# A change to a kernel

A Trainium2 kernel in raw Bass. Each change is traced through the code before it is run; then its result is given, and at the end why.

## The inputs

The reference program's inputs, by name, type and shape:

~~~text
x: float32 [64, 64, 1024]
cond_512: float32 [64, 128]
L0_cond_weights: float32 [4, 64, 64, 3]
L0_cond_biases: float32 [4, 64]
L0_cond_mod_w: float32 [4, 64, 128]
L0_cond_mod_b: float32 [4, 64]
L1_cond_weights: float32 [4, 64, 64, 3]
L1_cond_biases: float32 [4, 64]
L1_cond_mod_w: float32 [4, 64, 128]
L1_cond_mod_b: float32 [4, 64]
L2_cond_weights: float32 [4, 64, 64, 3]
L2_cond_biases: float32 [4, 64]
L2_cond_mod_w: float32 [4, 64, 128]
L2_cond_mod_b: float32 [4, 64]
L3_cond_weights: float32 [4, 64, 64, 3]
L3_cond_biases: float32 [4, 64]
L3_cond_mod_w: float32 [4, 64, 128]
L3_cond_mod_b: float32 [4, 64]
~~~

## The kernel

This version passes the check below. Parts that the changes do not touch are left out, as marked.

~~~python
from contextlib import ExitStack
import numpy as np
import concourse.bass as bass
from concourse import mybir
F32 = mybir.dt.float32
F32R = mybir.dt.float32r
ALU = mybir.AluOpType
ACT = mybir.ActivationFunctionType
IDENT = ACT.Identity
NB, C, L, SD = 64, 64, 1024, 128
NBLK, NLAY, K = 4, 4, 3
NL = NBLK * NLAY
SCALE = 1.0 / float(np.sqrt(C * K ** 2))
EPS = 1e-8
M = L // 2
XW = M + 1
ZPAD = 2
GS = 8
NG = NB // GS
NR = 3
QS = 4
STEPS = [(p % NG, p // NG) for p in range(NG * NBLK)]
NS = len(STEPS)
NN = NS * GS
NQ = NN // QS
# ... lines 26 to 43 stand in the diff
NY, NO, NS_ = 8, 3, 8
YT, OT, ST = 0, NY * C, (NY + NO) * C
NSET = NS_ * C
HEAD = NB + 2 * NL + C
SMALL = HEAD + 7 * K + (8 + 3) * K
LT = {2: 0, 0: 1, 3: 2}
NJ = 7
RJ = slice(1, 6)
ALLBLUR = [1, 6, 15, 20, 15, 6, 1]
ZP, OP, VG, EP = 0, 2, 4, 6
LEFT, RIGHT = 0, 1
Z_L, Z_R2, Z_R1 = 0, 1, 2
Y_IN, Y_R2, Y_R1, Y_OUT, Y_RX = 0, 1, 2, 3, 4
P_R2, P_R1, P_L, Q_R2, Q_R1, Q_L, B_L, B_R = range(8)
S_R2, S_R1, S_OUT, S_L, S_R = range(5)
ENDS = ((0, 1), (M - 2, M - 1), (M - 1, M))
def blur_table():
    t = np.zeros((2 * C, NJ * K), np.float32)
    for half in range(2):
# ... lines 63 to 83 left out
def build(nc, x, ends, pack, taps, w3in, small, sets, out):
    ctx = ExitStack()
    with ctx:
# ... lines 87 to 90 left out
        ps = ctx.enter_context(nc.psum_tensor("ps", [128, 8, 512], F32))
        pk = sb("pk", [128, NBLK, WALL])
        w3f = sb("w3f", [128, NBLK, 2, C])
# ... lines 94 to 105 left out
        names = ["S0", "T1", "bz", "bx", "E1", "E2", "D3", "ub", "sbb", "c3"]
        tab = {n: sb(f"t_{n}", [128, NBLK, NB]) for n in names}
        Bk = sb("Bk", [128, NBLK + 1, NB])
# ... lines 109 to 131 left out
        wts = sb("wts", [C, 3, C])
        LC = NLAY * C
# ... lines 134 to 136 left out
        wsq = xcols(0, LC * K)[0:C].rearrange("p (l t c) -> p l t c", l=NLAY, t=K)
        wsum = wsq[:, :, 0, :]
        ssq = xcols(LC * K, LC)[0:C].rearrange("p (l b) -> p l b", l=NLAY)
        sall, dall, var, tmp = (xcols(LC * K + (1 + i) * LC, LC).rearrange("p (l b) -> p l b", l=NLAY) for i in range(4))
        bv = xcols(LC * (K + 5), 3 * NB)[0:C].rearrange("p (i b) -> p i b", i=3)
# ... lines 142 to 148 left out
        mwT = pk[:, :, OFF_MW:OFF_W1T].rearrange("p k (l c) -> p k l c", l=NLAY)
# ... lines 150 to 158 left out
        s = {n: sem(f"s_{n}") for n in [
            "c_small", "w3in",
            "w2hi", "w0hi", "wl", "w2l", "w0l", "rp", "rf", "rhi", "rl", "rt", "rdd", "S0", "wsq", "w1t", "w2f", "wa2", "wa", "coef", "w0f", "wb", "w3rest",
            "ws", "wts", "Sp", "sq", "Dp", "var", "rcp", "var0", "sqrt", "e2", "warm",
            "Sp2", "sall", "wsq2", "sq2", "Dp2", "Dp01",
            "bv1", "bp1", "bv2", "bp2", "tabs",
# ... lines 165 to 168 left out
            "xend", "xr", "xg", "zE", "zv", "ze", "yE", "yv", "ye", "sE", "sv", "se", "oE", "ov", "en",
            "eap",
            "dve_set", "chp"]}
        s_pack = [sem(f"s_pack{k}") for k in range(NBLK)]
        s_taps = [sem(f"s_taps{k}") for k in range(NBLK)]
        s_sets = [sem(f"s_sets{k}") for k in range(NBLK)]
# ... lines 175 to 195 left out
        def edge_at(n):
            for k in range(NBLK):
                i = n - k * NB - (EDGE_SLOT if k else FIRST_EDGES)
                if i in EDGE_STEPS:
                    return k, EDGE_STEPS.index(i)
            return None, None
        def ends_at(n):
            for k in range(NBLK):
                if n == (k * NB + GATHER if k else FIRST_EDGES - 3):
                    return k
            return None
        def finished_at(n):
            first = (NBLK - 1) * NB
            start = first + EDGE_SLOT + EDGE_STEPS[-1] + 1
            done, at = [], first
            for i in range(start, n + 1):
                done = list(range(at, min(at + 4, i - 1, NN)))
                at += len(done)
            return done
        def loads_at(n):
            last = (NBLK - 1) * NB + NR * GS
            for m in (n + 10, n + 13):
                if m % GS == 0 and NR * GS <= m < NN and (m >= last) == (m == n + 10):
                    return range(m, m + GS, 2)
# ... lines 220 to 229 stand in the diff
            return at + ([(k + 1, BUILD[i])] if i in BUILD and k + 1 < NBLK else [])
        def sets_at(n):
            k, i = n // NB, n % NB
            if n == max(BUILD_FIRST) + 1:
                return 0
            return k + 1 if i == max(BUILD) + 1 and k + 1 < NBLK else None
        block = ctx.enter_context(nc.Block())
        @block.sync
        def _(sp):
            def load(n):
                p, use = pair_of(n)
                st, k, b, sl = where(n)
                if use > 1:
                    sp.wait_ge(s_out[p], 32 * (use - 1))
                    if where(n - NR * GS)[1] < NBLK - 1:
                        sp.wait_ge(s["xr"], st - NR + 1)
                if k >= 1:
                    q, made = pair_of(n - NB)
                    sp.wait_ge(s_out[q], 32 * made)
                src = out if k else x
                sp.dma_start(X[:, sl:sl + 2, :], src[b:b + 2].rearrange("b p m -> p b m")).then_inc(s_in[p], 16)
            def store(n):
                p, use = pair_of(n)
                st, k, b, sl = where(n)
                if k < NBLK - 1:
# ... lines 255 to 286 left out
            for k in range(1, NBLK):
# ... lines 288 to 291 left out
            for n in range(NN + 4):
                if n < NN and sets_at(n) is not None:
                    k = sets_at(n)
                    sp.wait_ge(s["eto"], k + 1)
                    sp.dma_start(pk[:, k, ST:ST + NSET], sets[k]).then_inc(s_sets[k], 16)
                if 1 <= n <= (NBLK - 1) * NB:
                    store(n - 1)
                for m in finished_at(n):
                    store(m)
                for m in loads_at(n):
                    load(m)
            for n in range(NN - NR * GS, NN, 2):
                p, use = pair_of(n)
                sp.wait_ge(s_out[p], 32 * use)
            sp.wait_ge(s["olast"], 16)
        @block.tensor
        def _(pe):
            fl = ps[:, EP:EP + 2, :].rearrange("p k n -> p (k n)")
            def twice(at, n, a, b, first=True, last=True):
                for h in range(2):
                    m = pe.matmul(fl[h * C:(h + 1) * C, at:at + n], a, b, start=first, stop=last, skip_group_check=True)
                return m
            def setup(k, stage):
# ... lines 315 to 333 stand in the diff
                    pe.wait_ge(s["wts"], k + 1)
                    m = pe.matmul(fl[0:C, 0:NB], wts[:, LT[2], :], bv[:, 0, :], start=True, stop=True, skip_group_check=True)
                    if k >= 1:
                        m = twice(NB, NB, wts[:, LT[0], :], bv[:, 2, :])
# ... lines 338 to 344 stand in the diff
                    m = twice(l * NB, NB, mwT[:, 0, l, :], styleT)
                return m
            def first_demod(layers):
                for l in layers:
                    for t in range(K):
                        m = twice(512 + l * NB, NB, wsq[:, 3 if l == 1 else LT[l], t, :], ssq[:, l, :], t == 0, t == K - 1)
                return m
            def idle_products(count):
                for _ in range(count):
                    pe.matmul(ps[:, OP + 1, 0:256], zl[1][:, ZPAD:ZPAD + 128], zl[1][:, ZPAD:ZPAD + 256], start=True, stop=True,
                              skip_group_check=True)
            pe.wait_ge(s["idle"], 1)
            idle_products(11)
            pe.wait_ge(s["c_small"], 16)
            twice(2 * NB, NB, mw2first, styleT).then_inc(s["Sp2"], 1)
            pe.wait_ge(s["wsq2"], 1)
            pe.wait_ge(s["sq2"], 1)
            first_demod((2,)).then_inc(s["Dp2"], 1)
            pe.wait_ge(s_pack[0], 16)
            first_styles((3, 1, 0)).then_inc(s["Sp"], 1)
            idle_products(10)
            pe.wait_ge(s["wsq"], 1)
            pe.wait_ge(s["sq"], 1)
# ... lines 368 to 448 left out
            def g_products(q):
# ... lines 450 to 453 left out
                seen = set()
                for jw, o, at, bank, both in g_pairs():
                    if both:
                        add(at, h[:, jw:jw + 2, :], vh[:, o, :, :], first=bank not in seen)
                        add(at, l[:, jw:jw + 2, :], vh[:, o, :, :])
                        seen.add(bank)
                pe.wait_ge(s["vl"], q + 1)
                for jw, o, at, bank, both in g_pairs():
                    if both:
                        add(at, h[:, jw:jw + 2, :], vl[:, o, :, :])
                if k == 0:
                    if q == 0:
                        pe.wait_ge(s["rdd"], 64)
                else:
                    pe.wait_ge(s["rt"], k)
                for jw, o, at, bank, both in g_pairs():
                    if not both:
                        add(at, d[:, jw:jw + 2, :], vh[:, o + 1, :, :], first=bank not in seen)
                        m = add(at, dl[:, jw:jw + 2, :], vh[:, o + 1, :, :])
# ... lines 473 to 479 stand in the diff
                    return ps[rows, bank, slot * NB:(slot + n) * NB]
# ... lines 481 to 493 stand in the diff
                        mm(at(EP + 1, to, 1, top), yt[:, k, slot, :], ze[:, of, :], first, last)
                        mm(at(EP + 1, to, 1, low), yt[:, k, slot + 1, :], ze[:, of, :], first, last)
                    mm(at(EP + 1, Y_RX, 1, top), yt[:, k, 6, :], ze[:, Z_R1, :], True, True)
                    mm(at(EP + 1, Y_RX, 1, low), yt[:, k, 1, :], ze[:, Z_R1, :], True, False)
                    mm(at(EP + 1, Y_IN, 1, top), yt[:, k, 2, :], ze[:, Z_L, :], True, True)
                    mm(at(EP + 1, Y_RX, 1, low), yt[:, k, 5, :], ze[:, Z_R2, :], False, True).then_inc(s["yE"], 1)
# ... lines 500 to 505 stand in the diff
                    mm(at(EP, S_R), st_[:, k, 6:8, :], ye[:, B_R, :], True, True).then_inc(s["sE"], 1)
                else:
                    pe.wait_ge(s["se"], k + 1)
                    pe.wait_ge(s["eto"], k + 1)
                    mm(at(EP + 1, LEFT, 1, top), ot[:, k, 0, :], se[:, S_L, :], True, True)
                    mm(at(EP + 1, LEFT, 1, low), ot[:, k, 0, :], se[:, S_OUT, :], True, False)
                    mm(at(EP + 1, RIGHT, 1, top), ot[:, k, 0, :], se[:, S_R2, :], True, False)
                    mm(at(EP + 1, LEFT, 1, low), ot[:, k, 1, :], se[:, S_L, :], False, True)
                    mm(at(EP + 1, RIGHT, 1, top), ot[:, k, 1, :], se[:, S_R1, :], False, True)
                    mm(at(EP + 1, RIGHT, 1, low), ot[:, k, 2, :], se[:, S_R, :], True, True).then_inc(s["oE"], 1)
            v_products(0)
            conv0(0)
            g_products(0)
            conv0(1)
            pe.wait_ge(s["z0"], 1)
            for n in range(NN):
                if n == 0:
                    convg(n)
                elif n + 1 < NN:
                    conv0(n + 1)
# ... lines 526 to 544 stand in the diff
                    v_products(v_at(n))
        @block.scalar
        def _(act):
            act.dma_start(pk[0:C, 0, OFF_WT:OFF_WT + K * C], taps[0, 0:C, 0:K * C]).then_inc(s["wa2"], 16)
            act.dma_start(pk[:, 0, OFF_W1T:OFF_W2], pack[0, :, OFF_W1T:OFF_W2]).then_inc(s["w1t"], 16)
            act.dma_start(pk[:, 0, 0:OFF_W1T], pack[0, :, 0:OFF_W1T]).then_inc(s_pack[0], 16)
            def squares(k):
                act.activation(wsq[:, 0:3], wT[:, k], ACT.Square)
                act.activation(wsq[:, 3], w1T[0:C, k], ACT.Square).then_inc(s["wsq"], 1)
            def w2hi(k):
                if k >= NW:
                    act.wait_ge(s["V"], (k - NW + 1) * NB // QS)
                act.activation(w2h[:, k % NW], w2f[:, k], ACT.Copy)
                for h in range(2):
                    ins = act.activation(w2d[h * C:(h + 1) * C, k % NW], w2f[0:C, k], ACT.Copy)
                ins.then_inc(s["w2hi"], 1)
            def w0hi(k):
                if k >= NW:
                    act.wait_ge(s["conv0"], (k - NW + 1) * NB)
# ... lines 564 to 581 left out
            def setup(k, stage):
                if stage == SQUARES:
                    act.wait_ge(s_pack[k], 16)
                    act.wait_ge(s_taps[k], 16)
                    act.wait_ge(s["Dp"], k)
                    squares(k)
                    w2hi(k)
                    w0hi(k)
                elif stage == RECIP:
                    root(slice(0, NLAY), k + NPART)
                elif stage == SPLIT_W:
                    rhi(k)
                    rdouble(k)
# ... lines 595 to 598 left out
                    p, use = pair_of(n)
                    act.wait_ge(s_in[p], 16 * use)
                else:
                    act.wait_ge(s["eap"], applied(st))
                if n >= 3:
                    act.wait_ge(s["conv0"], n - 2)
                act.activation(xh[n % 3][:, 0:XW], X[:, sl, :], ACT.Copy, scale=tab["S0"][:, k, b:b + 1]) \
                    .then_inc(s["xhi"], 1)
            def zhi(n):
                st, k, b, sl = where(n)
                act.wait_ge(s["conv0"], n + 1)
                if k:
                    act.wait_ge(s["bv2"], k + 1)
                else:
                    act.wait_ge(s["bx0"], 1)
                if n >= 2:
                    act.wait_ge(s["convg"], n - 1)
                act.activation(zh[n % 2][:, ZPAD:ZPAD + M], ps[:, ZP + n % 2, :], IDENT,
                               bias=tab["bx"][:, k, b:b + 1]).then_inc(s["zhi"], 1)
# ... lines 618 to 623 stand in the diff
                if q >= 1:
                    act.wait_ge(s["V"], q)
                act.activation(w3h[:, :, :, :], w3q[:, :, :, :], ACT.Copy).then_inc(s["w3h"], 1)
            def vhi(q):
                act.wait_ge(s["vf"], q + 1)
                if q >= 1:
                    act.wait_ge(s["G"], q)
                act.activation(vh[:, 0:2, :, :], vf[:, 0:2, :, :], ACT.Copy).then_inc(s["vh"], 1)
                act.activation(vh[0:C, 2:4, :, :], vf[0:C, 1:3, :, :], ACT.Copy).then_inc(s["vh2"], 1)
            def ghi(h):
                act.wait_ge(s["gp"], h // 2 + 1)
                if h >= 3:
                    act.wait_ge(s["convg"], 2 * (h - 2))
                src, dst = gp[:, 2 * (h % 2):2 * (h % 2) + 2, :, :], gh[h % 3]
                act.activation(dst[:, :, 0:8:2, :], src, ACT.Copy).then_inc(s["gh"], 1)
                act.activation(dst[C:128, :, 1:8:2, :], src[0:C], ACT.Copy)
                act.activation(dst[0:C, :, 1:6:2, :], src[C:128, :, 1:4, :], ACT.Copy).then_inc(s["ghs"], 1)
            def ghi_first(i):
                act.wait_ge(s["gp0"], i + 1)
# ... lines 643 to 649 left out
            act.activation(wsq[:, LT[2]], wT[:, 0, LT[2]], ACT.Square).then_inc(s["wsq2"], 1)
            act.wait_ge(s["c_small"], 16)
            act.wait_ge(s["Sp2"], 1)
            act.activation(ssq[:, 2, :], ps[0:C, EP, 2 * NB:3 * NB], ACT.Square, bias=vec[0:C, 2:3]).then_inc(s["sq2"], 1)
# ... lines 654 to 661 left out
            act.activation(ssq[:, 0:2, :], sall[0:C, 0:2], ACT.Square)
            act.activation(ssq[:, 3, :], sall[0:C, 3], ACT.Square).then_inc(s["sq"], 1)
# ... lines 664 to 670 left out
            for layers in (PARTS[1], PARTS[2]):
                act.activation(var[:, layers, :], ps[:, EP + 1, layers.start * NB:layers.stop * NB]
# ... lines 673 to 694 left out
            for n in range(2, NN):
# ... lines 696 to 699 left out
                for half in range(2):
                    if n - 1 - half >= 0 and g_at(n - 1 - half) is not None:
                        ghi(2 * g_at(n - 1 - half) + half)
                if v_at(n - 1) is not None:
                    vhi(v_at(n - 1))
                k, stages = setup_at(n)
                for stage in stages:
                    setup(k, stage)
                if v_at(n + 1) is not None:
                    w3hi(v_at(n + 1))
                if where(n)[1] == NBLK - 1:
                    xb(n)
        @block.vector
        def _(dve):
            chain = [0]
            def link(ins):
                chain[0] += 1
                ins.then_inc(s["dve_set"], 1)
                dve.wait_ge(s["dve_set"], chain[0])
            def bc(a, n):
                return a.unsqueeze(2).broadcast_to([a.shape[0], a.shape[1], n])
            fl = ps[:, EP:EP + 2, :].rearrange("p k n -> p (k n)")
            def recip(l, count):
                if count > NPART:
                    dve.wait_ge(s["var"], count - NPART)
                dve.reciprocal(tmp[:, l, :], var[:, l, :]).then_inc(s["rcp"], 1)
            def styles(k):
                dve.tensor_copy(tab["S0"][:, k, :], sall[:, 0, :]).then_inc(s["S0"], 1)
            def newton(l, count):
                dve.wait_ge(s["sqrt"], count)
                a, b, c = tmp[:, l, :], dall[:, l, :], var[:, l, :]
                link(dve.scalar_tensor_tensor(a, b, -0.5 * SCALE, b, ALU.mult, ALU.mult))
                link(dve.tensor_tensor(a, a, c, ALU.mult))
                link(dve.scalar_tensor_tensor(b, a, 1.5 * SCALE, b, ALU.add, ALU.mult))
            def setup(k, stage):
                T = {n: t[:, k, :] for n, t in tab.items()}
                mb, bi = vec[:, 4 * k:4 * k + 4], [vec[:, NL + 4 * k + l:NL + 4 * k + l + 1] for l in range(NLAY)]
                def ch(a):
                    return a.broadcast_to([128, NB])
                if stage == SQUARES:
                    dve.wait_ge(s["wsq"], k + 1)
                    link(dve.tensor_tensor(wsum, wsq[:, :, 0, :], wsq[:, :, 1, :], ALU.add))
                    dve.tensor_tensor(wsum, wsum, wsq[:, :, 2, :], ALU.add).then_inc(s["ws"], 1)
                elif stage == STYLE:
                    dve.wait_ge(s["Sp"], k + 1)
                    link(dve.tensor_tensor(sall, fl[:, 0:4 * NB].rearrange("p (l b) -> p l b", l=NLAY), bc(mb, NB), ALU.add))
                    dve.tensor_tensor(ssq, sall[0:C], sall[0:C], ALU.mult).then_inc(s["sq"], 1)
# ... lines 747 to 753 stand in the diff
                elif stage == NEWTON:
                    newton(slice(0, NLAY), k + NPART)
                    dve.tensor_tensor(T["E2"], sall[:, 3, :], dall[:, 2, :], ALU.mult).then_inc(s["e2"], 1)
                elif stage == TABLES:
                    link(dve.scalar_tensor_tensor(tmp[:, 0, :], var[:, 0, :], 1.0 / (SCALE * SCALE), dall[:, 0, :],
                                                  ALU.mult, ALU.mult))
                    dve.tensor_tensor(T["T1"], dall[:, 0, :], dall[:, 1, :], ALU.mult)
                    dve.tensor_tensor(T["E1"], sall[:, 2, :], sall[:, 1, :], ALU.mult)
                    link(dve.tensor_tensor(T["bz"], tmp[:, 0, :], ch(bi[0]), ALU.mult))
                    dve.tensor_copy(T["D3"], dall[:, 3, :])
                    link(dve.scalar_tensor_tensor(T["ub"], sall[:, 2, :], 2.0, ch(bi[1]), ALU.mult, ALU.mult))
                    dve.tensor_tensor(T["sbb"], sall[:, 3, :], ch(bi[2]), ALU.mult)
                    dve.tensor_tensor(bv[:, 2, :], sall[0:C, 0, :], Bk[0:C, k, :], ALU.mult)
                    dve.tensor_copy(bv[:, 0, :], T["ub"][0:C]).then_inc(s["bv1"], 1)
                elif stage in (R_TAP0, R_TAP1, R_TAP2):
                    t = stage - R_TAP0
                    w = w1T[:, k, t, :].unsqueeze(1).broadcast_to([128, 5, C])
                    link(dve.tensor_tensor(rf[min(t, 1)][:, RJ], w, bc(coef.rearrange("p (j t) -> p j t", t=K)[:, RJ, t], C),
                                           ALU.mult))
                    if t == 1:
                        link(dve.tensor_tensor(rf[0][:, RJ], rf[0][:, RJ], rf[1][:, RJ], ALU.add))
                    elif t == 2:
                        dve.tensor_tensor(rf[0][:, RJ], rf[0][:, RJ], rf[1][:, RJ], ALU.add).then_inc(s["rf"], 1)
                elif stage == SPLIT_W:
                    dve.wait_ge(s["w2hi"], k + 1)
                    dve.wait_ge(s["w0hi"], k + 1)
                    dve.tensor_tensor(w0l[:, k % NW], w0f[:, k], w0h[:, k % NW].bitcast(F32), ALU.subtract).then_inc(s["w0l"], 1)
                    dve.tensor_tensor(w2l[:, k % NW], w2f[:, k], w2h[:, k % NW].bitcast(F32), ALU.subtract).then_inc(s["w2l"], 1)
                    for h in range(2):
                        ins = dve.tensor_tensor(w2dl[h * C:(h + 1) * C, k % NW], w2f[0:C, k], w2h[0:C, k % NW].bitcast(F32), ALU.subtract)
                    ins.then_inc(s["wl"], 1)
                elif stage == SPLIT_R:
                    dve.wait_ge(s["rhi"], k + 1)
                    dve.tensor_tensor(rl[:, k % NW, RJ], rf[0][:, RJ], rh[:, k % NW, RJ].bitcast(F32), ALU.subtract).then_inc(s["rl"], 1)
                    for h in range(2):
                        ins = dve.tensor_tensor(rdl[h * C:(h + 1) * C, k % NW, RJ], rf[0][0:C, RJ],
                                                rh[0:C, k % NW, RJ].bitcast(F32), ALU.subtract)
                    ins.then_inc(s["rt"], 1)
                elif stage == BIAS_U:
                    dve.wait_ge(s["bp1"], k + 1)
                    if k >= 1:
                        dve.tensor_tensor(T["bx"], fl[:, NB:2 * NB], T["bz"], ALU.add)
                    link(dve.tensor_tensor(bv[:, 1, :], fl[0:C, 0:NB], T["E2"][0:C], ALU.mult))
# ... lines 797 to 803 stand in the diff
            dve.memset(zl[1][:, ZPAD:ZPAD + 256].bitcast(F32), 0.0).then_inc(s["idle"], 1)
            dve.memset(Bk[:, 0, :], 0.0)
            link(dve.memset(eps[:, :], EPS))
            def xlo(n):
                st, k, b, sl = where(n)
                dve.wait_ge(s["xhi"], n + 1)
                dve.scalar_tensor_tensor(xl[n % 3][:, 0:XW], X[:, sl, :], tab["S0"][:, k, b:b + 1],
                                         xh[n % 3][:, 0:XW].bitcast(F32), ALU.mult, ALU.subtract).then_inc(s["xlo"], 1)
            def zlo(n):
                st, k, b, sl = where(n)
                dve.wait_ge(s["zhi"], n + 1)
                dve.scalar_tensor_tensor(zl[n % 2][:, ZPAD:ZPAD + M], ps[:, ZP + n % 2, :], tab["bx"][:, k, b:b + 1],
                                         zh[n % 2][:, ZPAD:ZPAD + M].bitcast(F32), ALU.add, ALU.subtract) \
                    .then_inc(s["zlo"], 1)
            def xnew(n):
                st, k, b, sl = where(n)
                dve.wait_ge(s["convg"], n + 1)
                if k == NBLK - 1:
                    dve.wait_ge(s["xb"], b + 1)
                dve.scalar_tensor_tensor(X[:, sl, 0:M], ps[:, OP + n % 2, :], tab["D3"][:, k, b:b + 1], X[:, sl, 0:M],
                                         ALU.mult, ALU.add).then_inc(s["xnew"], 1)
            def xlast():
# ... lines 826 to 828 left out
                for part, name in ((0, "cglast"), (1, "convg")):
                    dve.wait_ge(s[name], 1 if part == 0 else n + 1)
                    c = slice(M // 2, M) if part else slice(0, M // 2)
                    dve.scalar_tensor_tensor(X[:, sl, c], ps[:, EP if part else OP + n % 2, c], tab["D3"][:, k, b:b + 1], X[:, sl, c],
# ... lines 833 to 864 left out
            def edge(k, stage):
# ... lines 866 to 869 left out
                if stage == 0:
                    dve.wait_ge(s["zE"], k + 1)
                    dve.tensor_tensor(ze[:, :, :], got(EP, 3), t("bz", 3), ALU.add).then_inc(s["zv"], 1)
# ... lines 873 to 877 left out
                elif stage == 2:
                    dve.wait_ge(s["sE"], k + 1)
                    dve.tensor_tensor(se[:, :, :], got(EP, 5), t("E2", 5), ALU.mult).then_inc(s["sv"], 1)
                else:
# ... lines 882 to 884 left out
                    o, d3, e = got(EP + 1, 2), t("D3", 2), en[:, k % 2]
                    dve.scalar_tensor_tensor(e[C:128], o[C:128], -1.0, d3[C:128], ALU.mult, ALU.mult)
                    dve.scalar_tensor_tensor(e[0:C, LEFT], o[0:C, LEFT], -1.0, d3[0:C, 0], ALU.mult, ALU.mult)
                    dve.tensor_tensor(e[0:C, RIGHT], o[0:C, RIGHT], d3[0:C, 0], ALU.mult).then_inc(s["ov"], 1)
# ... lines 889 to 906 left out
            def first_var(layers):
                lo, hi = 512 + layers.start * NB, 512 + layers.stop * NB
                link(dve.tensor_scalar(var[:, layers, :], fl[:, lo:hi].rearrange("p (l b) -> p l b", b=NB),
                                       SCALE * SCALE, EPS, ALU.mult, ALU.add))
            T0 = {n: t[:, 0, :] for n, t in tab.items()}
            bias0 = [vec[:, NL + l:NL + l + 1].broadcast_to([128, NB]) for l in range(NLAY)]
# ... lines 913 to 922 left out
            dve.wait_ge(s["Sp"], 1)
            dve.tensor_tensor(sall, fl[:, 0:4 * NB].rearrange("p (l b) -> p l b", l=NLAY), bc(vec[:, 0:NLAY], NB), ALU.add) \
# ... lines 925 to 927 left out
            link(dve.tensor_tensor(T0["E2"], sall[:, 3, :], dall[:, 2, :], ALU.mult))
# ... lines 929 to 931 left out
            link(dve.tensor_tensor(T0["E1"], sall[:, 2, :], sall[:, 1, :], ALU.mult))
# ... lines 933 to 942 left out
            link(dve.scalar_tensor_tensor(tmp[:, 0, :], var[:, 0, :], 1.0 / (SCALE * SCALE), dall[:, 0, :], ALU.mult, ALU.mult))
# ... lines 944 to 958 left out
            newton(PARTS[2], 3)
            link(dve.tensor_copy(T0["D3"], dall[:, 3, :]))
            glo(1)
            xlo(3)
            zlo(2)
            xnew(0)
            gscale(1).then_inc(s["gp"], 1)
            xlo(4)
            link(dve.scalar_tensor_tensor(T0["ub"], sall[:, 2, :], 2.0, bias0[1], ALU.mult, ALU.mult))
            dve.tensor_tensor(T0["sbb"], sall[:, 3, :], bias0[2], ALU.mult)
            dve.tensor_copy(T0["bz"], T0["bx"])
            dve.tensor_copy(bv[:, 0, :], T0["ub"][0:C]).then_inc(s["bv1"], 1)
            for n in range(2, NN):
                if n + 3 < NN:
                    xlo(n + 3)
                xnew(n - 1)
                if n + 1 < NN:
                    zlo(n + 1)
                if v_at(n - 1) is not None:
# ... lines 978 to 990 stand in the diff
                if v_at(n) is not None:
                    vfull(v_at(n))
                if g_at(n) is not None:
                    gscale(g_at(n)).then_inc(s["gp"], 1)
            xlast()
        @block.gpsimd
        def _(pool):
            counts, open_ = {"w3q": 1, "w3l": 1, "rp": 2}, {}
            def sig(ins, name="chp", by=1):
                ins.then_inc(s[name], by)
                counts[name] = open_[name] = counts.get(name, 0) + by
            def fence():
                for name, n in open_.items():
                    pool.wait_ge(s[name], n)
                open_.clear()
            def link(ins):
                sig(ins)
                fence()
            def pads(a, cols):
                link(pool.memset(a[:, cols].bitcast(F32), 0.0))
# ... lines 1011 to 1014 left out
            for a in gh + gl:
                link(pool.memset(a[0:C, :, 7, :].bitcast(F32), 0.0))
            sig(pool.memset(ye[0:C, Q_R1, :], 0.0), "z0")
            for a in (rh, rl, rd, rdl):
                link(pool.memset(a[:, :, 0:NJ:NJ - 1, :].bitcast(F32), 0.0))
# ... lines 1020 to 1024 left out
            link(pool.tensor_tensor(etmp[:, RJ], w, c, ALU.mult))
# ... lines 1026 to 1034 left out
                    pool.wait_ge(s["e2"], k)
                    pool.wait_ge(s["w3rest"], 16)
                pool.wait_ge(s["w3l"], q)
                e = tab["E2"][:, k, b:b + QS].unsqueeze(1).unsqueeze(3).broadcast_to([128, 2, QS, C])
                w = w3f[:, k, :, :].unsqueeze(2).broadcast_to([128, 2, QS, C])
                sig(pool.tensor_tensor(w3q[:, :, :, :], w, e, ALU.mult), "w3q")
            def w3lo(q):
                pool.wait_ge(s["w3h"], q + 1)
                fence()
                hi = w3h[:, :, :, :].bitcast(F32)
                link(pool.tensor_tensor(w3h[C:128, 1], w3q[C:128, 1], hi[C:128, 1], ALU.subtract))
                sig(pool.tensor_tensor(w3l[:, :, :], w3q[:, 0], hi[:, 0], ALU.subtract), "w3l")
            def build(k, i):
                if i == 0:
                    if k == 0:
                        pool.wait_ge(s["wb"], 32)
                        pool.wait_ge(s["wa"], 16)
                    if k >= 1:
                        pool.wait_ge(s["rt"], k)
# ... lines 1054 to 1060 stand in the diff
                for t in range(K):
                    w = src[:, t, :].unsqueeze(1).broadcast_to([128, n, C])
                    c = ecoef[:, of, t].unsqueeze(2).broadcast_to([128, n, C])
                    link(pool.tensor_tensor(etmp[:, 0:n] if t else dst, w, c, ALU.mult))
                    if t:
                        sig(pool.tensor_tensor(dst, dst, etmp[:, 0:n], ALU.add), ("ety", "eto")[i] if t == K - 1 else "chp")
                        fence()
            def tap_sums(k):
                if k == 0:
                    pool.wait_ge(s["wa2"], 16)
                    pool.wait_ge(s["wa"], 16)
                else:
                    pool.wait_ge(s_taps[k], 16)
                    pool.wait_ge(s["bp2"], k)
                link(pool.tensor_tensor(wts[:, :, :], wT[:, k, :, 0, :], wT[:, k, :, 1, :], ALU.add))
                sig(pool.tensor_tensor(wts[:, :, :], wts[:, :, :], wT[:, k, :, 2, :], ALU.add), "wts")
            def per_sample(name, k, cols):
                return tab[name][:, k, :].unsqueeze(1).broadcast_to([128, cols, NB])
            def gather(st):
                g, k = STEPS[st]
                pool.wait_ge(s["xnew"], GS * (st + 1))
                xv = X[:, st % NR * GS:(st % NR + 1) * GS, :]
                for i, (a, b) in enumerate(ENDS):
                    sig(pool.tensor_copy(xr[:, i:6:3, g * GS:(g + 1) * GS], xv[:, :, a:b + 1].rearrange("p s c -> p c s")),
# ... lines 1085 to 1094 stand in the diff
                    sig(pool.tensor_tensor(xr[C:128, 0:3:2], xr[C:128, 0:3:2], e[C:128], ALU.add))
                    sig(pool.tensor_tensor(xr[C:128, 4], xr[C:128, 4], e[C:128, RIGHT], ALU.add))
                    sig(pool.tensor_tensor(xr[0:C, 3:6:2], xr[0:C, 3:6:2], e[0:C], ALU.add))
                fence()
                ub = tab["ub"][:, k, :]
                sig(pool.tensor_copy(ye[C:128, Q_L], ub[C:128]))
                sig(pool.tensor_scalar(ye[0:C, B_L], ub[0:C], 0.125, None, ALU.mult))
                sig(pool.tensor_scalar(ye[C:128, B_R], ub[C:128], 0.125, None, ALU.mult))
                fence()
                if k:
                    link(pool.tensor_tensor(xe[:, :, :], xr[:, :, :], Bk[:, k, :].unsqueeze(1).broadcast_to([128, 6, NB]), ALU.add))
                    link(pool.memset(xe[0:C, 0], 0.0))
                    link(pool.memset(xe[C:128, 5], 0.0))
                sig(pool.tensor_tensor(xe[:, :, :], xe[:, :, :], per_sample("S0", k, 6), ALU.mult), "xg")
                fence()
            def edge_z(k):
                pool.wait_ge(s["zv"], k + 1)
                sig(pool.tensor_tensor(ze[:, :, :], ze[:, :, :], per_sample("T1", k, 3), ALU.mult), "ze")
            def edge_y(k):
                pool.wait_ge(s["yv"], k + 1)
                fence()
                ub = per_sample("ub", k, 3)
                link(pool.tensor_tensor(ye[:, P_R2:P_L + 1], yq[:, Y_R2:Y_OUT + 1], ub, ALU.add))
                sig(pool.tensor_tensor(ye[0:C, Q_R2:B_R + 1:B_R - Q_R2], yq[0:C, Y_R1:Y_RX + 1:2], ub[0:C, 0:2], ALU.add))
                sig(pool.tensor_tensor(ye[0:C, Q_L], yq[0:C, Y_IN], ub[0:C, 0], ALU.add))
                sig(pool.tensor_tensor(ye[C:128, Q_R1:B_L + 1:2], yq[C:128, Y_R2:Y_OUT + 1:2], ub[C:128, 0:2], ALU.add))
                sig(pool.tensor_tensor(ye[C:128, Q_R2], yq[C:128, Y_RX], ub[C:128, 0], ALU.add))
                fence()
                sig(pool.tensor_tensor(ye[C:128, P_R1], ye[C:128, P_R1], ye[C:128, B_R], ALU.subtract), "ye")
                fence()
            def edge_s(k):
                pool.wait_ge(s["sv"], k + 1)
                sf = se[:, S_R2:S_OUT + 1]
# ... lines 1128 to 1133 stand in the diff
                fence()
            def edge_apply(st):
                g, k = STEPS[st]
                b = g * GS
                for i in range(0, GS, 2):
                    p, use = pair_of(st * GS + i)
                    pool.wait_ge(s_in[p], 16 * use)
                xv = X[:, st % NR * GS:(st % NR + 1) * GS, :]
                ev = en[:, (k - 1) % 2, :, b:b + GS].rearrange("p e s -> p s e")
                fence()
                at, to = xv[C:128, :, 0:M:M - 1], xv[0:C, :, 1:M + 1:M - 1]
                link(pool.tensor_tensor(at, at, ev[C:128], ALU.add))
                link(pool.tensor_scalar(xv[C:128, :, M], Bk[C:128, k, b:b + GS], -1.0, None, ALU.mult))
                sig(pool.tensor_tensor(to, to, ev[0:C], ALU.add))
                sig(pool.tensor_scalar(xv[0:C, :, 0], Bk[0:C, k, b:b + GS], -1.0, None, ALU.mult), "eap")
                fence()
            def finish(n):
                st, k, b, sl = where(n)
                if n < NN - 1:
# ... lines 1153 to 1166 left out
            for n in range(NN):
# ... lines 1168 to 1170 left out
                if i == GATHER and st >= 1 and STEPS[st - 1][1] < NBLK - 1:
                    gather(st - 1)
                if ends_at(n) is not None:
# ... lines 1174 to 1176 left out
                k, stage = edge_at(n)
                if k is not None:
                    (edge_z, edge_y, edge_s, edge_o)[stage](k)
                if v_at(n + 1) is not None:
                    w3lo(v_at(n + 1))
                if v_at(n + 2) is not None:
# ... lines 1183 to 1187 left out
                if n % NB == TAP_SUMS and n // NB + 1 < NBLK:
# ... lines 1189 to 1192 left out
def kernel(**inputs):
# ... lines 1194 to 1205 left out
    pack = np.zeros((NBLK, 128, PACK), np.float32)
    taps = np.zeros((NBLK, 128, WALL - PACK), np.float32)
    sets = np.zeros((NBLK, 128, NS_, C), np.float32)
    w3in = np.zeros((128, NBLK, 2, C), np.float32)
    small = np.zeros((128, SMALL), np.float32)
    ends = np.ascontiguousarray(xin[:, :, [a for a, b in ENDS] + [b for a, b in ENDS]].transpose(1, 2, 0))
    small[:, 0:NB] = np.asarray(inputs["cond_512"]).T
    small[:, HEAD:HEAD + 7 * K] = blur_table()
    small[:, HEAD + 7 * K:] = edge_tables()
    for k in range(NBLK):
# ... lines 1216 to 1218 left out
        p[:, 0:NLAY * C] = mw.transpose(2, 0, 1).reshape(SD, NLAY * C)
        p1 = p[:, NLAY * C:NLAY * C + K * C].reshape(128, K, C)
        p2 = np.zeros((128, 4, C), np.float32)
        p0 = np.zeros((128, 4, C), np.float32)
        for h in range(2):
# ... lines 1224 to 1228 left out
            small[r, NB + NLAY * k:NB + NLAY * (k + 1)] = mb.T
            small[r, NB + NL + NLAY * k:NB + NL + NLAY * (k + 1)] = bias.T
        p0[0:C, 0], p0[0:C, 2], p0[0:C, 3] = wt[0, 0], wt[0, 2], wt[0, 1]
        p0[C:128, 0], p0[C:128, 1], p0[C:128, 3] = wt[0, 1], wt[0, 0], wt[0, 2]
        p[:, NLAY * C:NLAY * C + K * C] = p1.reshape(128, K * C)
        p[:, OFF_W2:OFF_WT] = p2.reshape(128, 4 * C)
        taps[k, :, OFF_W0 - PACK:] = p0.reshape(128, 4 * C)
        if k == 0:
            small[:, NB + 2 * NL:HEAD] = mw[2].T
        for h in range(2):
            r = slice(h * C, (h + 1) * C)
            for l, at in LT.items():
                taps[k, r, at * K * C:(at + 1) * K * C] = wt[l].transpose(1, 0, 2).reshape(C, K * C)
            taps[k, r, 3 * K * C:4 * K * C] = w[1].transpose(0, 2, 1).reshape(C, K * C)
        for rows, slots in ((slice(0, C), (1, 0, None, 2, 1, 0, None, 2)), (slice(C, 128), (2, 1, 0, None, 0, None, 2, 1))):
            for slot, t in enumerate(slots):
                if t is not None:
                    sets[k, rows, slot] = wt[2, t]
    out = nc.dram_tensor("out_x", (NB, 128, XW), F32, kind="ExternalOutput").ap()
    build(nc, dram("x_in", xin), dram("ends_in", ends), dram("pack_in", pack), dram("taps_in", taps),
          dram("w3_in", w3in.reshape(128, NBLK * 2 * C)), dram("small_in", small), dram("sets_in", sets.reshape(NBLK, 128, NSET)), out)
# ... lines 1250 to 1255 left out
~~~

## The check

Each version is built for the chip and then run in the instruction-level simulator with its race detector on. The run must end, and the outputs must be finite and agree with the reference within bounds. A version can fail by a data race, a semaphore race, a deadlock, NaN or inf, wrong values, a read of memory that it has not written, or a refusal by the build. The simulator fills memory that was never written with NaN and refuses most reads of bytes that still belong to an earlier tile.

## Change 1, to the kernel above

~~~diff
--- before.py
+++ after.py
@@ -26,18 +26,19 @@
 V_LEAD, G_LEAD = 7, 4
 V_LATE, G_LATE = {0: -3, 2: 1}, {1: 0}
 NW = 2
-FIRST_EDGES, EDGE_SLOT, EDGE_STEPS = 48, 4, (0, 3, 5, 7)
+FIRST_EDGES, EDGE_SLOT, EDGE_STEPS = 14, 4, (0, 3, 5, 7)
 GATHER, APPLY = 1, 2
 TAP_SUMS, FIRST_TAP_SUMS = 21, 4
 PARTS = (slice(2, 3), slice(0, 2), slice(3, 4))
 NPART = len(PARTS)
 BUILD = {36: 0, 40: 1}
-BUILD_FIRST = {28: 0, 32: 1}
+BUILD_FIRST = {12: 0, 16: 1}
 SQUARES, STYLE, DEMOD, NEWTON, TABLES, BIAS_U, BIAS_S, SPLIT_W, R_TAP0, R_TAP1, R_TAP2, SPLIT_R, RECIP = range(13)
-SETUP_SLOTS = {16: (SQUARES, R_TAP0), 18: (DEMOD,), 19: (RECIP, R_TAP1), 20: (NEWTON,), 22: (R_TAP2,),
-               23: (TABLES,), 24: (SPLIT_W,), 25: (BIAS_U, SPLIT_R), 26: (BIAS_S,)}
-FIRST_BIAS = {8: BIAS_U, 10: BIAS_S}
-STYLE_SLOT, FIRST_STYLE = EDGE_SLOT + EDGE_STEPS[-1], 17
+SECOND_SLOTS = {16: (SQUARES, R_TAP0), 23: (RECIP, R_TAP1), 24: (NEWTON,), 26: (R_TAP2,), 27: (TABLES,), 28: (SPLIT_W,),
+                29: (BIAS_U, SPLIT_R)}
+SETUP_SLOTS = {8: (SQUARES, R_TAP0), 19: (RECIP, R_TAP1), 20: (NEWTON,), 22: (R_TAP2,), 23: (TABLES,), 24: (SPLIT_W,),
+               25: (BIAS_U, SPLIT_R)}
+LAST_BIAS_S, FIRST_BIAS_U = 26, 8
 OFF_MW, OFF_W1T, OFF_W2, OFF_WT, OFF_W1N, OFF_W0 = 0, 256, 448, 704, 1280, 1472
 PACK = OFF_WT
 WALL = OFF_W0 + 4 * C
@@ -220,10 +221,13 @@
             return ()
         def setup_at(n):
             k, i = n // NB + 1, n % NB
-            return (k, SETUP_SLOTS.get(i, ())) if k < NBLK else (None, ())
-        def style_at(n):
-            k, i = n // NB + 1, n % NB
-            return k if k < NBLK and i == (STYLE_SLOT if k > 1 else FIRST_STYLE) else None
+            if k == NBLK - 1 and i == LAST_BIAS_S:
+                return k, (BIAS_S,)
+            return (k, (SECOND_SLOTS if k == 1 else SETUP_SLOTS).get(i, ())) if k < NBLK else (None, ())
+        def behind(k, stage):
+            if stage == 1:
+                return ([(k, BIAS_S)] if k < NBLK - 1 else []) + ([(k + 1, STYLE)] if k + 1 < NBLK else [])
+            return [(k + 1, DEMOD)] if stage == 3 and k + 1 < NBLK else []
         def build_at(n):
             k, i = n // NB, n % NB
             at = [(0, BUILD_FIRST[n])] if n in BUILD_FIRST else []
@@ -315,19 +319,16 @@
                 if stage == STYLE:
                     pe.wait_ge(s_pack[k], 16)
                     pe.wait_ge(s["bv2"], k)
-                    if k >= 2:
-                        pe.wait_ge(s["sv"], k)
+                    pe.wait_ge(s["zv"], k)
                     for l in range(NLAY):
                         m = twice(l * NB, NB, mwT[:, k, l, :], styleT)
                     m.then_inc(s["Sp"], 1)
                 elif stage == DEMOD:
                     pe.wait_ge(s["sq"], k + 1)
                     pe.wait_ge(s["ws"], k)
-                    pe.wait_ge(s["tabs"], k)
-                    if k >= 2:
-                        pe.wait_ge(s["ov"], k)
+                    pe.wait_ge(s["sv"], k)
                     for l in range(NLAY):
-                        m = twice(512 + l * NB, NB, wsum[:, 3 if l == 1 else LT[l], :], ssq[:, l, :])
+                        m = twice(l * NB, NB, wsum[:, 3 if l == 1 else LT[l], :], ssq[:, l, :])
                     m.then_inc(s["Dp"], 1)
                 elif stage == BIAS_U:
                     pe.wait_ge(s["bv1"], k + 1)
@@ -338,7 +339,9 @@
                     m.then_inc(s["bp1"], 1)
                 elif stage == BIAS_S:
                     pe.wait_ge(s["bv2"], k + 1)
-                    m = twice(512, NB, wts[:, LT[3], :], bv[:, 1, :])
+                    if k < NBLK - 1:
+                        pe.wait_ge(s["zv"], k + 1)
+                    m = twice(4 * NB, NB, wts[:, LT[3], :], bv[:, 1, :])
                     m.then_inc(s["bp2"], 1)
             def first_styles(layers):
                 for l in layers:
@@ -473,7 +476,6 @@
                         seen.add(bank)
                 m.then_inc(s["G"], 1)
             def edge(k, stage):
-                started = min(NBLK, max(2, k + 1))
                 def mm(out_ap, w, a, first, last):
                     return pe.matmul(out_ap, w, a, start=first, stop=last, skip_group_check=True)
                 def at(bank, slot, n=1, rows=slice(0, 128)):
@@ -481,13 +483,14 @@
                 top, low = slice(0, C), slice(C, 128)
                 if stage == 0:
                     pe.wait_ge(s["xg"], k + 1)
-                    pe.wait_ge(s["bv2"], started)
+                    pe.wait_ge(s["bv2"], k + 1)
                     for d in range(2):
                         m = mm(at(EP, 0, 3), w0f[:, k, 2 * d:2 * d + 2, :], xe[:, 3 * d:3 * d + 3, :], d == 0, d == 1)
                     m.then_inc(s["zE"], 1)
                 elif stage == 1:
                     pe.wait_ge(s["ze"], k + 1)
-                    pe.wait_ge(s["tabs"], started)
+                    if k:
+                        pe.wait_ge(s["ov"], k)
                     pe.wait_ge(s["ety"], k + 1)
                     for to, slot, of, first, last in ((Y_R2, 2, Z_R1, True, False), (Y_R2, 6, Z_R2, False, True),
                                                       (Y_R1, 4, Z_R1, True, True), (Y_OUT, 0, Z_L, True, True)):
@@ -500,6 +503,9 @@
                 elif stage == 2:
                     pe.wait_ge(s["ye"], k + 1)
                     pe.wait_ge(s_sets[k], 16)
+                    if k < NBLK - 1:
+                        pe.wait_ge(s["sq"], k + 2)
+                        pe.wait_ge(s["tabs"], k + 1)
                     mm(at(EP, S_R2, 3), st_[:, k, 0:2, :], ye[:, P_R2:P_L + 1, :], True, False)
                     mm(at(EP, S_R2, 3), st_[:, k, 2:4, :], ye[:, Q_R2:Q_L + 1, :], False, True)
                     mm(at(EP, S_L), st_[:, k, 4:6, :], ye[:, B_L, :], True, True)
@@ -526,19 +532,21 @@
                 k, stages = setup_at(n)
                 for stage in stages:
                     setup(k, stage)
-                if n in FIRST_BIAS:
-                    setup(0, FIRST_BIAS[n])
+                if n == FIRST_BIAS_U:
+                    setup(0, BIAS_U)
                 if g_at(n) is not None and n not in G_LATE:
                     g_products(g_at(n))
                 k, stage = edge_at(n)
                 if k is not None and stage < 3:
                     edge(k, stage)
+                    for job in behind(k, stage):
+                        setup(*job)
                 if n > 0:
                     convg(n)
                 if k is not None and stage == 3:
                     edge(k, stage)
-                if style_at(n) is not None:
-                    setup(style_at(n), STYLE)
+                    for job in behind(k, stage):
+                        setup(*job)
                 if n in G_LATE:
                     g_products(g_at(n))
                 if v_at(n) is not None:
@@ -618,6 +626,7 @@
             def xb(n):
                 st, k, b, sl = where(n)
                 act.wait_ge(s["xlo"], n + 1)
+                act.wait_ge(s["tabs"], NBLK)
                 act.activation(X[:, sl, :], X[:, sl, :], IDENT, bias=Bk[:, NBLK, b:b + 1]).then_inc(s["xb"], 1)
             def w3hi(q):
                 act.wait_ge(s["w3q"], q + 1)
@@ -747,7 +756,7 @@
                     styles(k)
                 elif stage == DEMOD:
                     dve.wait_ge(s["Dp"], k + 1)
-                    dve.tensor_scalar(var, fl[:, 512:512 + 4 * NB].rearrange("p (l b) -> p l b", l=NLAY),
+                    dve.tensor_scalar(var, fl[:, 0:4 * NB].rearrange("p (l b) -> p l b", l=NLAY),
                                       SCALE * SCALE, EPS, ALU.mult, ALU.add).then_inc(s["var"], 1)
                 elif stage == RECIP:
                     recip(slice(0, NLAY), k + NPART)
@@ -797,7 +806,9 @@
                     dve.tensor_tensor(bv[:, 1, :], bv[:, 1, :], T["sbb"][0:C], ALU.add).then_inc(s["bv2"], 1)
                 elif stage == BIAS_S:
                     dve.wait_ge(s["bp2"], k + 1)
-                    link(dve.tensor_tensor(T["c3"], fl[:, 512:512 + NB], T["D3"], ALU.mult))
+                    if k < NBLK - 1:
+                        dve.wait_ge(s["Sp"], k + 2)
+                    link(dve.tensor_tensor(T["c3"], fl[:, 4 * NB:5 * NB], T["D3"], ALU.mult))
                     link(dve.tensor_tensor(beta, T["c3"], ch(bi[3]), ALU.add))
                     link(dve.tensor_scalar(T["c3"], T["c3"], -1.0, None, ALU.mult))
                     dve.tensor_tensor(Bk[:, k + 1, :], Bk[:, k, :], beta, ALU.add).then_inc(s["tabs"], 1)
@@ -978,13 +989,13 @@
                     vlo(v_at(n - 1))
                 if edge_at(n)[0] is not None:
                     edge(*edge_at(n))
-                if style_at(n) is not None:
-                    setup(style_at(n), STYLE)
+                    for job in behind(*edge_at(n)):
+                        setup(*job)
                 k, stages = setup_at(n)
                 for stage in stages:
                     setup(k, stage)
-                if n in FIRST_BIAS:
-                    setup(0, FIRST_BIAS[n])
+                if n == FIRST_BIAS_U:
+                    setup(0, BIAS_U)
                 for half in range(2):
                     if n - 1 - half >= 0 and g_at(n - 1 - half) is not None:
                         glo(2 * g_at(n - 1 - half) + half)
@@ -1054,7 +1065,6 @@
                     pool.wait_ge(s["rl"], k + 1)
                     pool.wait_ge(s["wl"], k + 1)
                     pool.wait_ge(s["w2l"], k + 1)
-                    pool.wait_ge(s["bp2"], k + 1)
                 dst, src = ((yt[:, k], w1n[:, k]), (ot[:, k], wT2[:, k, LT[3]]))[i]
                 of = (slice(0, NY), slice(NY, NY + NO))[i]
                 n = of.stop - of.start
@@ -1085,10 +1095,11 @@
                         "xr" if i == 2 else "chp")
                 fence()
             def ends_ready(k):
-                pool.wait_ge(s["tabs"], k + 1)
+                pool.wait_ge(s["bv2"], k + 1)
                 if k == 0:
                     pool.wait_ge(s["xend"], 16)
                 else:
+                    pool.wait_ge(s["tabs"], k)
                     pool.wait_ge(s["zE"], k)
                     pool.wait_ge(s["sE"], k)
                     e = en[:, (k - 1) % 2]
@@ -1128,6 +1139,7 @@
                 sig(pool.tensor_tensor(sf, sf, per_sample("sbb", k, 3), ALU.add), "se")
             def edge_o(k):
                 pool.wait_ge(s["ov"], k + 1)
+                pool.wait_ge(s["tabs"], k + 1)
                 fence()
                 full = en[0:C, k % 2, RIGHT]
                 sig(pool.tensor_tensor(full, full, tab["c3"][0:C, k, :], ALU.add), "en")
~~~

### Trace

1. Hunks in order.
 - Constants: block 0 edges move to n=14,17,19,21 (ends at 11); BUILD_FIRST to 12,16; SECOND_SLOTS for block 1; SETUP_SLOTS loses DEMOD and both BIAS_S slots.
 - `setup_at`, `behind`: STYLE, BIAS_S and DEMOD now follow edge stages 1 and 3; BIAS_S 3 stays at n=154.
 - PE setup: STYLE waits `zv`; DEMOD moves from bank EP+1 to EP columns 0..255; BIAS_S moves to EP columns 256..319.
 - PE edge: waits become `bv2`>=k+1, `ov`>=k, and stage 2 adds `sq`>=k+2 and `tabs`>=k+1.
 - PE, DVE loops: call `behind`.
 - ACT `xb`: waits `tabs`>=NBLK.
 - DVE: DEMOD and BIAS_S read new columns; BIAS_S waits `Sp`.
 - Pool: build loses `bp2`; `ends_ready` waits `bv2` and `tabs`; `edge_o` waits `tabs`.

2. Schedule by hand.
 - Block 0: BIAS_U 0 n=8, build 12 and 16, edges 14/17/19/21, BIAS_S 0 and STYLE 1 at 17, DEMOD 1 at 21.
 - Block 1 setup: SQUARES 16, RECIP 23, NEWTON 24, TABLES 27, BIAS_U 1 at 29.
 - Next: edges 68/71/73/75, BIAS_S 1 and STYLE 2 at 71, SQUARES 2 at 72, DEMOD 2 at 75, BIAS_U 2 at 89.
 - Last: edges 132/135/137/139 with BIAS_S 2, STYLE 3 at 135 and DEMOD 3 at 139; BIAS_U 3 at 153, BIAS_S 3 at 154; edges 196 to 203, for which `behind` returns nothing.
 Each (block, stage) occurs once on PE and once on DVE, so counts stay consecutive.

3. Can PE write EP while DVE reads it? The Trainium skill's PSUM page says two engines in one bank and quadrant collide even at disjoint columns, so bank order is needed.
 At n=17 PE issues yE (EP+1), BIAS_S 0 (EP slot 4), then STYLE 1 (EP 0..255). BIAS_S waits `zv`>=1, so DVE has read stage 0. DVE's BIAS_S read waits `pe`'s next write too: `dve.wait_ge(s["Sp"], k + 2)` gives Sp>=2, reached by STYLE 1. DVE then reads slot 4 and afterwards STYLE.
 PE's next EP write is sE at n=19, behind `sq`>=2 and `tabs`>=1. The first `sq` comes from the prologue and the second from STYLE 1, whose `sq` follows the linked read of `fl`. Both reads are covered.

4. DEMOD 1 at n=21 writes EP after `sv`>=1, which DVE raises after reading sE. DVE reads at Dp>=2. The following EP write, BIAS_U 1 at n=29, waits `bv1`>=2, raised by TABLES 1 after DEMOD in DVE order. `edge(1,0)` at 68 waits bv2>=2, past both BIAS_U reads. No overlap there.

5. BIAS_S 3 skips the `zv` and `Sp` waits. Before it, PE waits bv2>=4; DVE reached that after sv 3, so slot 4 is free. Is PE edge 0 at n=196 ordered after the DVE read at 154, since it waits only bv2>=4 and xg>=4? The pool raises xg 4 after `gather(23)` at n=193, which waits `xnew` >= `GS * (st + 1)` = 192. xnew 192 comes from DVE at n=192, beyond 154. Ordered through `xg`.

6. EP+1 for block 0: `tabs`>=started is gone. Prologue demods used EP+1, read by DVE `first_var` and by ACT. yE at n=17 waits `ze`>=1, which follows `zv`, which DVE issues after `newton(PARTS[2], 3)` waiting sqrt>=3. Those reads are finished. For k>=1 `ov`>=k covers the oE read of the previous block; oE itself follows `se`, thus `yv`.

7. Accumulation bits: a start=True matmul clears the bank's bits on the quadrants that it writes. Does any open group lose them? Edge 0's pair, stage 2's S_R2 pair and stage 1's groups are issued without a setup between them; BIAS_S, STYLE and DEMOD are single start=True products. Old data remain readable, and DVE reads slot 4 after STYLE cleared only bits. Values survive.

8. Build now overwrites `pk[:, 0]` at n=12: yt is columns 0..511, ot 512..703, over mwT, w1T and w2f; sets go to 704..1215, over wT. Are readers finished without `bp2`? The pool still waits rl, wl, w2l >= k+1, and at n=9 gather(0) waited xnew>=8 and at n=11 bv2>=1, all past the prologue's Sp wait on DVE. For k=2 at n=100, rl>=3 is SPLIT_R 2 (n=89), after STYLE 2 on DVE and R_TAP2, so PE's mwT reads are done. wT[0] was summed by the pool at n=4, before eto. Closed by the rl wait. The old bp2 wait could not have stayed in time: BIAS_S 1 is at 71, build(1) at 36.

9. `wts` is rewritten by `tap_sums(k)` after bp2>=k: n=21 needs BIAS_S 0 (17), n=85 needs 71, n=149 needs 135. BIAS_S k uses wts of block k: at 71 it is still block 1's. bv[:, 1] from n=29 is not rewritten until 89. Both hold.

10. Bk and c3. TABLES 1 (27) reads Bk[1] from BIAS_S 0 (17); TABLES 2 (87) follows 71; TABLES 3 (151) follows 135; all DVE. Pool `ends_ready(k)` waits `tabs`>=k. `edge_apply` reads Bk[k] later than `edge_o(k-1)`, which now waits tabs>=k. c3[k] is read in `edge_o` after tabs>=k+1; `xb` reads Bk[4] after tabs>=4. Pool's reads of the tables `ub`, `sbb`, `T1` of block 0 follow bv2 or `zv`, later than the prologue writes.

11. Scratch. STYLE 2 at 71 rewrites sall and ssq: ssq's PE reader finished at Dp>=2; sall's printed readers are DVE itself. SQUARES 2 at 72 rewrites wsq after Dp>=2; DEMOD 2 waits ws>=2. Moving SQUARES to i=8 also moves w2hi/w0hi: they wait V>=16, conv0>=64 for k=2, already reached at n=72; for k=3 V>=32, conv0>=128 by 136. rf at R_TAP0 follows DVE's wsq wait, behind ACT's earlier rhi and rdouble calls.

12. Deadlock walk. n=8: PE BIAS_U waits wts (pool 4). Pool 11 waits bv2 (DVE 8). PE 14 waits xg; pool 14 waits zv. PE 17 waits ze and ety (pool 12). PE 19 waits ye (pool 17), sets (SP 17, eto from pool 16), sq and tabs (DVE 17). PE 21 waits se (pool 19), eto; DEMOD waits ws>=1 (DVE 16).
 On DVE, edge work at n=17 precedes only its later jobs; PE's edge 1 and its followers come before convg(17) and ask DVE for nothing later than zv. DVE at 21 waits oE, which PE issues after convg(21). convg is left out; by `where`-order its operands zlo(21) come from DVE n=20, and glo for that group should be earlier still given G_LEAD=4. SP's wait at n=17 needs pool 16 only. `ends_ready(1)` at 65 needs tabs 1, zE 1, sE 1, long met. DVE's Sp>=3 at 71 needs PE's STYLE 2, queued right behind BIAS_S 1. No cycle appears.

13. xe for block 0: gather(0) at n=9 writes xr, but block 0 reads `xe`, which `if k:` alone derives from xr. No clash with the earlier ends time.

14. Legality: new PSUM operands are read only by DVE and written by PE, within one bank; nothing new touches pool with PSUM. Slot 4 is columns 256..319, under 512.

15. Forecast: no fault stands. The riskiest new access is DVE's slot-4 read while PE writes STYLE in the same bank, closed by `dve.wait_ge(s["Sp"], k + 2)` and by `sq`/`tabs` in stage 2. Residual risk lies in left-out lines, chiefly convg's and g_at's alignment with the new n values. A pass is expected.

Verdict before the run: it passes the check (chance of passing: 86 in 100).

### Result

The version passed the check.

## Why change 1 passed

A near version failed with a data race:

~~~text
PsumBankConflict: PSUM bank conflict (core 0): DVE READ(ps) and the earlier PE WRITE(ps) both use PSUM bank 6, partitions 0-31, and nothing orders them: the earlier instruction is PE instruction #593 and engine DVE is only synchronized with PE instructions through #586.
Prior Instruction I-1815 :  PE Matmult out=[dt.float32@ps_set+3264:[[4096, 64], [1, 64]]] in=[dt.float32@misc_set:[[214, 128], [1, 64]], dt.float32@pk_set+1920:[[6912, 128], [1, 64]]] start_tensor_calc=True stop_tensor_calc=True tile_size=(128, 64) tile_position=(0, 0) 
[cut]
~~~

From that version to this one:

~~~diff
--- before.py
+++ after.py
@@ -807,4 +807,6 @@
                 elif stage == BIAS_S:
                     dve.wait_ge(s["bp2"], k + 1)
+                    if k < NBLK - 1:
+                        dve.wait_ge(s["Sp"], k + 2)
                     link(dve.tensor_tensor(T["c3"], fl[:, 4 * NB:5 * NB], T["D3"], ALU.mult))
                     link(dve.tensor_tensor(beta, T["c3"], ch(bi[3]), ALU.add))
~~~

The weak place is PSUM bank `EP` at n=17. PE issues `BIAS_S` 0 into `fl` columns 256..319 and, right behind it, `STYLE` 1 into columns 0..255 of the same bank. DVE's `dve.wait_ge(s["bp2"], k + 1)` orders its read only behind the first job. The rule comes from the message and the Trainium skill's PSUM page: two engines may not use one bank and quadrant at once, even at disjoint columns.

`dve.wait_ge(s["Sp"], k + 2)` holds the c3 read until `STYLE` 1 has finished. PE's next write there, edge stage 2, waits `tabs`, which DVE raises after the c3 read, and `sq`, which DVE raises after both reads.

The near version lacks that one wait. Its message names a PE write at offset 3264, which is 6*512 + 3*64: bank 6, layer 3. The `pk_set` operand at 1920 is 1728 + 192, so block 1, layer 3 of `mwT`: `STYLE` 1. Its eight matmuls make the seventh #593 if #586 ends `BIAS_S` 0, exactly where DVE's knowledge stops. The DVE instruction is cut; the added wait stands directly before the `T["c3"]` read, and the `STYLE` read after it already waits for `Sp`, so it is the `T["c3"]` read.

On a chip. No chip run of this version is shown, and a pass in the simulator leaves that open.

The trace in hindsight. The forecast was right. Step 3 decided it: it named disjoint columns in one bank and closed them with the `Sp` wait, then `sq` and `tabs`. Step 1 is false in "loses DEMOD and both BIAS_S slots": `SETUP_SLOTS` lost one `BIAS_S`, at 26; the other stood in `FIRST_BIAS` at 10. No later step rests on it. Step 11 is false in "sall's printed readers are DVE itself": in its prologue ACT squares `sall[0:C, 0:2]` and `sall[0:C, 3]` into `ssq`. Those reads come before the `sq` that the prologue's demodulation waits for, long before n=71, so the conclusion stands. Step 12 partly guesses, with "should be earlier still", about `glo` and left-out `convg` waits; step 11 leans on left-out V and `rf` timing. The pass settles these doubts for the simulator only.

To carry over. When two PE jobs for different consumers are moved into one PSUM bank and quadrant back to back, check that the reader of the first waits for the second job's completion too, unless the second job waits for that read, and that the bank's next writer waits for the reads, whatever columns they use.
